# A change to a kernel

A Trainium2 kernel in raw Bass. Each change is traced through the code before it is run; then its result is given, and at the end why.

## The inputs

The reference program's inputs, by name, type and shape:

~~~text
L0_attn_x: float32 [1, 2048, 128]
L0_attn_Wq: float32 [128, 128]
L0_attn_bq: float32 [128]
L0_attn_Wk: float32 [128, 128]
L0_attn_bk: float32 [128]
L0_attn_Wv: float32 [128, 128]
L0_attn_bv: float32 [128]
L0_attn_Wo: float32 [128, 128]
L0_attn_bo: float32 [128]
L0_attn_Wpk: float32 [128, 128]
L0_attn_bpk: float32 [128]
L0_attn_Wpq: float32 [128, 128]
L0_attn_bpq: float32 [128]
L0_attn_rel_emb: float32 [128, 128]
L0_ffn_q_nw: float32 [255, 128]
L0_ffn_q_nb: float32 [255]
L0_ffn_q_w1: float32 [256, 128, 16]
L0_ffn_q_b1: float32 [256, 16]
L0_ffn_q_w2: float32 [256, 16, 128]
L0_ffn_q_b2: float32 [256, 128]
L0_ffn_k_nw: float32 [255, 128]
L0_ffn_k_nb: float32 [255]
L0_ffn_k_w1: float32 [256, 128, 16]
L0_ffn_k_b1: float32 [256, 16]
L0_ffn_k_w2: float32 [256, 16, 128]
L0_ffn_k_b2: float32 [256, 128]
L0_ffn_v_nw: float32 [255, 128]
L0_ffn_v_nb: float32 [255]
L0_ffn_v_w1: float32 [256, 128, 16]
L0_ffn_v_b1: float32 [256, 16]
L0_ffn_v_w2: float32 [256, 16, 128]
L0_ffn_v_b2: float32 [256, 128]
L0_ffn_f_nw: float32 [255, 128]
L0_ffn_f_nb: float32 [255]
L0_ffn_f_w1: float32 [256, 128, 16]
L0_ffn_f_b1: float32 [256, 16]
L0_ffn_f_w2: float32 [256, 16, 128]
L0_ffn_f_b2: float32 [256, 128]
L0_c: float32 [1, 128]
L0_wmod: float32 [128, 768]
~~~

## The kernel

This version passes the check below. Parts that the changes do not touch are left out, as marked.

~~~python
from contextlib import ExitStack
import numpy as np
import concourse.bass as bass
from concourse import mybir
ALU = mybir.AluOpType
ACT = mybir.ActivationFunctionType
AX = mybir.AxisListType
F32 = mybir.dt.float32
BF16 = mybir.dt.bfloat16
I32 = mybir.dt.int32
P = 128
D = 128
T = 2048
NT = T // P
BANK = 512
NB = T // BANK
H = 16
DK = D // H
SPAN = 64
R = 2 * SPAN
SCALE = float((3 * DK) ** -0.5)
# ... lines 22 to 24 left out
ROW_QK = len(PART_A) * DK
# ... lines 26 to 40 left out
    _, left, right = near_far(i)
    pieces = [(True, *left), (False, *right)]
    total = sum(b - a for _, a, b in pieces)
    size = total // FU
# ... lines 45 to 54 left out
FU = 4
# ... lines 56 to 58 left out
N_A = N_C2P + N_WIN + N_FAR + 1
RING = 3
# ... lines 61 to 64 left out
def setup_phase(nc, a, keep, scratch):
    x_nat, ident, modc, x_all = keep["x_nat"], keep["ident"], keep["modc"], None
    with ExitStack() as ctx:
        def sb(name, shape, dt=F32):
            return ctx.enter_context(nc.sbuf_tensor(name, shape, dt))
        def sem(name):
            return keep["semaphores"].enter_context(nc.semaphore(name))
# ... lines 72 to 100 left out
        mod_ps, xt_ps, pos_ps, qk_ps, aux_ps, v_ps, wo_ps = (
            sem(n) for n in ("mod_ps", "xt_ps", "pos_ps", "qk_ps", "aux_ps", "v_ps", "wo_ps"))
        xn_ok, hT_ok, pos_ok, q_ok, k_ok, ends_ok, wog_ok, v_ok, mod_ok = (
            sem(n) for n in ("xn_ok", "hT_ok", "pos_ok", "su_q_ok", "su_k_ok", "ends_ok", "wog_ok", "v_ok", "mod_ok"))
        ext_ok, q_parts, k_parts, k_left, aux_ok, aux_parts, stored = (
            sem(n) for n in ("ext_ok", "q_parts", "k_parts", "k_left", "aux_ok", "aux_parts", "stored"))
        var_ok, rstd_ok = sem("var_ok"), sem("rstd_ok")
        block = ctx.enter_context(nc.Block())
# ... lines 109 to 328 left out
def attention_phase(nc, keep, scratch):
    ident = keep["ident"]
    with ExitStack() as ctx:
        def sb(name, shape, dt=F32):
            return ctx.enter_context(nc.sbuf_tensor(name, shape, dt))
        def sem(name):
            return keep["semaphores"].enter_context(nc.semaphore(name))
        ring = ctx.enter_context(nc.psum_tensor("at_ring", [P, RING, BANK], F32))
        scores = ctx.enter_context(nc.psum_tensor("at_scores", [P, 2, 2, BANK], F32))
# ... lines 338 to 350 left out
        prob = sb("at_prob", [P, 4, 2 * BANK])
# ... lines 352 to 357 left out
        made, v_ok = sem("at_made"), sem("vh_ok")
# ... lines 359 to 361 left out
        score, exped, pv, ctx_kept = (sem(n) for n in ("score", "exped", "pv", "ctx_kept"))
        ctx_out = [sem("ctx_out0"), sem("ctx_out1")]
        block = ctx.enter_context(nc.Block())
# ... lines 365 to 380 left out
        def iterations(eng, run):
            run(0, 0, None, 1)
            run(1, 1, 0, 0)
            with eng.Fori(0, H // 2 - 2) as pair:
                run(2 * pair + 2, 0, 2 * pair + 1, 1)
                run(2 * pair + 3, 1, 2 * pair + 2, 0)
            run(H - 2, 0, H - 3, 1)
            run(H - 1, 1, H - 2, 0)
            run(None, 0, H - 1, 1)
# ... lines 390 to 470 left out
            def run(ha, pa, hb, pb):
                if ha is None:
                    return
                if not (isinstance(ha, int) and ha == 0):
                    mask_classes(ha)
                if not isinstance(ha, int) or ha > 1:
                    pool.wait_ge(pv, (ha - 1) * N_B)
                nc.gpsimd.tensor_copy(vh[:, pa, :, 0:DK], keep["v_all"][:, :, bass.ds(ha * DK, DK)]).then_inc(v_ok, 1)
            iterations(pool, run)
        @block.tensor
        def _(pe):
# ... lines 482 to 545 left out
            def scores_b(hb, pb, n):
                j, half = divmod(n, 2)
# ... lines 548 to 555 left out
                for b in range(2):
                    bank = scores[:, half, b, :]
                    i = first = 4 * (2 * half + b)
                    while i < first + 4:
# ... lines 560 to 574 left out
                        else:
# ... lines 576 to 578 left out
                            last = nc.tensor.matmul(bank[:, o:o + P * (e - i)],
                                                    (lb if i > j else rb)[:, pb, P * j:P * (j + 1)],
                                                    qb[:, pb, P * i:P * e], start=True, stop=True,
                                                    skip_group_check=True)
                            i = e
                last.then_inc(score, 1)
            def values_b(hb, pb, n):
                j, half = divmod(n, 2)
# ... lines 587 to 591 left out
                for b in range(2):
                    g = 2 * half + b
                    last = nc.tensor.matmul(ctx_ps[32 * g:32 * (g + 1), :], vh[:, pb, j, :],
                                            prob[:, n % 4, b * BANK:(b + 1) * BANK], start=(j == 0), stop=(j == NT - 1),
                                            skip_group_check=True)
                last.then_inc(pv, 1)
            def run(ha, pa, hb, pb):
                for kind, n in merged(ha, hb):
                    if kind == "a":
                        unit_a(ha, pa, n)
                    else:
                        scores_b(hb, pb, n)
                        if n > 1:
                            values_b(hb, pb, n - 2)
                if hb is not None:
                    values_b(hb, pb, N_B - 2)
                    values_b(hb, pb, N_B - 1)
            iterations(pe, run)
        @block.scalar
        def _(act):
            def run(ha, pa, hb, pb):
                for kind, n in merged(ha, hb):
# ... lines 614 to 621 left out
                    elif n < N_C2P:
                        act.wait_ge(unit, ha * (N_A - 1) + pos + 1)
                        half, qh, g = n // 4, n // 2 % 2, n % 2
# ... lines 625 to 639 left out
        def _(dve):
            nc.vector.memset(mx[:], -3.0e38).then_inc(cleared, 1)
            dve.wait_ge(cleared, 1)
            def run(ha, pa, hb, pb):
                if ha is not None:
# ... lines 645 to 664 left out
                    turned, left = ring[0:NT, (N_A - 1) % RING, 0:P], mleft[:, pa, :]
# ... lines 666 to 682 left out
    (step, _), _ = rows.ap
    return bass.AP(rows.tensor, rows.offset, [[1, CL], [step, DK], [1, TABW]])
def repeated(rows):
    (step, _), _ = rows.ap
# ... lines 687 to 690 left out
def output_phase(nc, keep, scratch):
    with ExitStack() as ctx:
        def sb(name, shape, dt=F32):
            return ctx.enter_context(nc.sbuf_tensor(name, shape, dt))
        def sem(name):
            return keep["semaphores"].enter_context(nc.semaphore(name))
        PART = T // DK
        ps = ctx.enter_context(nc.psum_tensor("ou_ps", [P, 8, BANK], F32))
        ctxT = sb("ou_ctxT", [P, T])
        den = sb("ou_den", [P, PART])
        spread = sb("ou_spread", [P, DK, H, DK])
        ones_row = sb("ou_ones", [1, P])
        loaded, made, inverse, bias_ps, biased, spread_ps, normed, out_ps, added = (
            sem(n) for n in ("ou_loaded", "ou_made", "inverse", "bias_ps", "ou_biased", "spread_ps", "normed",
                             "out_ps", "added"))
        block = ctx.enter_context(nc.Block())
        @block.sync
        def _(sp):
            den_src, ctx_src = scratch["ctx"][:, DK, :], scratch["ctx"][:, 0:DK, :]
            (head, _), (one, _) = den_src.ap
            sp.dma_start(den[:], bass.AP(den_src.tensor, den_src.offset, [[head, H], [PART * one, DK], [one, PART]])
                         ).then_inc(loaded, 16)
            for b in range(NB):
                cols = slice(b * BANK, (b + 1) * BANK)
                sp.dma_start(ctxT[:, cols], ctx_src[:, :, cols]).then_inc(loaded, 16)
        @block.gpsimd
        def _(pool):
            nc.gpsimd.memset(ones_row[:], 1.0).then_inc(made, 1)
            nc.gpsimd.memset(spread[:], 1.0).then_inc(made, 1)
            pool.wait_ge(made, 2)
            for n, sign in enumerate((1, -1)):
                nc.gpsimd.affine_select(out=spread[:], in_=spread[:], compare_op=ALU.is_ge, fill=0.0, base=0,
                                        pattern=[[-sign, DK], [-sign * DK, H], [0, DK]], channel_multiplier=sign
                                        ).then_inc(made, 1)
                pool.wait_ge(made, 3 + n)
        @block.tensor
        def _(pe):
# ... lines 728 to 731 left out
            for c in range(DK):
                b, half = divmod(c, 2)
# ... lines 734 to 746 left out
        def _(dve):
            dve.wait_ge(bias_ps, 1)
            nc.vector.tensor_tensor(keep["x_nat"][:], keep["x_nat"][:], ps[:, 4:5, 0:D].to_broadcast([P, NT, D]), ALU.add
                                    ).then_inc(biased, 1)
# ... lines 751 to 763 left out
NODES = 2 ** DEPTH - 1
LEAVES = 2 ** DEPTH
LW = 16
W1, W2, B1, B2 = 0, LW * D, 2 * LW * D, 2 * LW * D + LW
LEAF_ROW = B2 + D
SCALE_F = float(D ** -0.5)
def norm_phase(nc, a, keep):
    x_nat, ident, modc = keep["x_nat"], keep["ident"], keep["modc"]
    xf, xfT = keep["xf"], keep["xfT"]
    with ExitStack() as ctx:
        def sb(name, shape, dt=F32):
            return ctx.enter_context(nc.sbuf_tensor(name, shape, dt))
        def sem(name):
            return keep["semaphores"].enter_context(nc.semaphore(name))
# ... lines 778 to 784 left out
        rows_ps, vec, var_ok, rstd_ok, pooled, turned = (
            sem(n) for n in ("rows_ps", "no_vec", "no_var_ok", "no_rstd_ok", "pooled", "turned"))
        xf_ok, xfT_ok, nodes_in = sem("xf_ok"), sem("xfT_ok"), sem("nodes_in")
        block = ctx.enter_context(nc.Block())
        @block.sync
        def _(sp):
            nodes, n_loads = keep["nodes"], 0
            for n, tree in enumerate("qkvf"):
                sp.dma_start(nodes["nw"][:, n, :], a[f"{tree}_nwT"]).then_inc(nodes_in, 16)
                for c, size in enumerate(NODE_CHUNK):
                    sp.dma_start(nodes["nb"][0:size, n, c:c + 1], a[f"{tree}_nb"][c * P:c * P + size, :]
                                 ).then_inc(nodes_in, 16)
            for c, size in enumerate(NODE_CHUNK):
                sp.dma_start(nodes["paths"][0:size, c, :], a["paths"][c * P:c * P + size, :]).then_inc(nodes_in, 16)
            sp.dma_start(nodes["turns"][:], a["turns"]).then_inc(nodes_in, 16)
            sp.dma_start(nodes["number"][:], a["number"]).then_inc(nodes_in, 16)
            sp.wait_ge(nodes_in, 16 * (3 * 4 + 4))
        @block.gpsimd
        def _(pool):
# ... lines 804 to 820 left out
        def _(pe):
            for n, col in enumerate((4, 3)):
                last = nc.tensor.matmul(ps[:, 0, n * D:(n + 1) * D], modc[:, col:col + 1].to_broadcast([P, P]),
                                        ident[:], start=True, stop=True)
            last.then_inc(rows_ps, 1)
            for t in range(NT):
                pe.wait_ge(xf_ok, t + 1)
                last = nc.tensor.transpose(ps[:, 4 + t // 4, t % 4 * P:(t % 4 + 1) * P], xf[:, t, :], ident[:])
                if t % 4 == 3:
                    last.then_inc(turned, 1)
        @block.vector
        def _(dve):
# ... lines 833 to 838 left out
            def statistics(x, r):
                for t in range(NT):
                    ins = nc.vector.bn_stats(stats[:, t, :], x[:, t, :])
                step(ins)
                for t in range(NT):
                    ins = nc.vector.bn_aggr(mv[:, r, t, :], stats[:, t, :])
# ... lines 845 to 849 left out
            for t in range(NT):
                ins = nc.vector.tensor_scalar(h2[:, t, :], x_nat[:, t, :], mv[:, 0, t, 0:1], rstd[:, 0, t:t + 1],
# ... lines 852 to 863 left out
SLOTS = 4
NODE_CHUNK = (P, NODES - P)
def leaves_phase(nc, a, trees, keep, out=None):
    tag, N = trees[0], len(trees)
    ident, x, srcT, nodes, leaf = keep["ident"], keep["xf"], keep["xfT"], keep["nodes"], keep["leaf"]
    tree_no = ["qkvf".index(tree) for tree in trees]
    assert NT == SLOTS * NB and BANK == SLOTS * P
    with ExitStack() as ctx:
        def sb(name, shape, dt=F32):
            return ctx.enter_context(nc.sbuf_tensor(f"le_{tag}_{name}", shape, dt))
        def sem(name):
            return keep["semaphores"].enter_context(nc.semaphore(f"le_{tag}_{name}"))
# ... lines 876 to 878 left out
        ROUTE, NAMED = SLOTS, SLOTS + 2
        BACK = SLOTS
        rows = sb("rows", [P, SLOTS, LEAF_ROW])
        index = sb("index", [P, SLOTS], I32)
        prod1 = sb("prod1", [P, LW, D])
        prod2 = sb("prod2", [P, SLOTS, LW, D])
        hid = sb("hid", [P, SLOTS, 3, LW])
        went = sb("went", [P, 2, BANK], BF16)
        hit = sb("hit", [P, 2, BANK], BF16)
        if out is not None:
            mixT = sb("mixT", [P, SLOTS, D])
            outs = sb("outs", [P, SLOTS, D])
        gathered, summed, kept = sems("gathered"), sems("summed"), sems("kept")
        if out is not None:
            finished, stored = sems("finished"), sems("stored")
            back = sem("back")
        indexed, asked, multiplied, reduced, biased, active, scaled, b2_read = (
            sem(n) for n in ("indexed", "asked", "multiplied", "reduced", "biased", "active", "scaled", "b2_read"))
        logits, decided, counted, found, named, routed = (
            sem(n) for n in ("logits", "decided", "counted", "found", "named", "routed"))
        block = ctx.enter_context(nc.Block())
        def lots(eng, run, first=None):
# ... lines 901 to 914 left out
        def _(pool):
            def run(n, k, uses, _lot, _next):
                pool.wait_ge(routed, uses + 1)
                for s in range(SLOTS):
                    pool.wait_ge(scaled, SLOTS * uses + s + 1)
                    pool.wait_ge(b2_read, SLOTS * uses + s + 1)
                    nc.gpsimd.tensor_copy(index[:, s:s + 1], leaf[:, tree_no[n], bass.ds(tile_of(k, s), 1)]
                                          ).then_inc(indexed, 1)
                    pool.wait_ge(indexed, SLOTS * uses + s + 1)
                    pool.sem_inc(asked, 1)
                    nc.gpsimd.indirect_dma_start(rows[:, s, :], None, a[f"{trees[n]}_leaves"],
                                                 bass.IndirectOffsetOnAxis(ap=index[:, s:s + 1], axis=0)
                                                 ).then_inc(gathered[s], 16)
            lots(pool, run)
        @block.vector
        def _(dve):
            def decide(n, lot):
                dve.wait_ge(logits, lot + 1)
                for c, size in enumerate(NODE_CHUNK):
                    nc.vector.tensor_scalar(went[0:size, c, :], ps[0:size, ROUTE + c, :],
                                            nodes["nb"][0:size, tree_no[n], c:c + 1], 0.0, ALU.add, ALU.is_gt
                                            ).then_inc(decided, 1)
            def find(lot):
                dve.wait_ge(counted, lot + 1)
                for c in range(2):
                    nc.vector.tensor_scalar(hit[:, c, :], ps[:, ROUTE + c, :], nodes["turns"][:, c:c + 1], None,
                                            ALU.is_equal).then_inc(found, 1)
            def keep_leaves(n, b, lot):
                dve.wait_ge(named, lot + 1)
                nc.vector.tensor_copy(leaf[:, tree_no[n], bass.ds(SLOTS * b, SLOTS)], ps[:, NAMED, 0:SLOTS]
                                      ).then_inc(routed, 1)
# ... lines 946 to 949 left out
            def hidden(n, k, uses, s):
                row, item = rows[:, s, :], SLOTS * uses + s
                dve.wait_ge(gathered[s], 16 * uses + 16)
                nc.vector.tensor_tensor(prod1[:], row[:, W1:W2].rearrange("p (l d) -> p l d", d=D),
                                        x[:, bass.ds(tile_of(k, s), 1), :].to_broadcast([P, LW, D]), ALU.mult
                                        ).then_inc(multiplied, 1)
                dve.wait_ge(multiplied, item + 1)
                nc.vector.tensor_reduce(hid[:, s, 0, :], prod1[:], AX.X, ALU.add).then_inc(reduced, 1)
                dve.wait_ge(reduced, item + 1)
                nc.vector.tensor_tensor(hid[:, s, 1, :], hid[:, s, 0, :], row[:, B1:B2], ALU.add).then_inc(biased, 1)
                if out is None:
                    dve.wait_ge(biased, item + 1)
                    nc.vector.tensor_scalar(hid[:, s, 2, :], hid[:, s, 1, :], 0.0, None, ALU.max).then_inc(active, 1)
            def run(n, k, uses, lot, nxt):
                hidden(n, k, uses, 0)
                hidden(n, k, uses, 1)
                if nxt is not None:
                    decide(nxt, lot)
                hidden(n, k, uses, 2)
                if nxt is not None:
                    find(lot)
                hidden(n, k, uses, 3)
                if nxt is not None:
                    keep_leaves(nxt, k, lot)
            lots(dve, run, first)
        @block.scalar
        def _(act):
            act.sem_inc(scaled, SLOTS)
            for s in range(SLOTS):
                act.sem_inc(kept[s], 1)
                if out is not None:
                    act.sem_inc(finished[s], 1)
                    act.sem_inc(stored[s], 1)
            def scale(uses, s):
                item = SLOTS * uses + s
                if out is not None:
                    act.wait_ge(biased, item + 1)
                    nc.scalar.activation(hid[:, s, 2, :], hid[:, s, 1, :], ACT.Gelu).then_inc(active, 1)
                act.wait_ge(active, item + 1)
                for l in range(LW):
                    ins = nc.scalar.mul(prod2[:, s, l, :], rows[:, s, W2 + l * D:W2 + (l + 1) * D],
                                        hid[:, s, 2, l:l + 1])
                ins.then_inc(scaled, 1)
            def keep_sum(n, k, uses, s):
                act.wait_ge(summed[s], uses + 1)
                if out is not None:
                    nc.scalar.mul(mixT[:, s, :], ps[:, s, 0:D], keep["modc"][:, 5:6]).then_inc(kept[s], 1)
                else:
                    nc.scalar.copy(keep["qkvT"][:, n, bass.ds(tile_of(k, s) * P, P)], ps[:, s, 0:D]
                                   ).then_inc(kept[s], 1)
            def finish(uses, s):
                act.wait_ge(back, SLOTS * uses + s + 1)
                act.wait_ge(stored[s], 16 * uses + 1)
                nc.scalar.copy(outs[:, s, :], ps[:, BACK + s, 0:D]).then_inc(finished[s], 1)
# ... lines 1004 to 1012 left out
            def run(n, k, uses, _lot, _next):
                for s in range(SLOTS):
                    scale(uses, s)
                    end_of(n, k, uses, s)
                if out is None:
                    keep_sum(n, k, uses, SLOTS - 1)
# ... lines 1019 to 1024 left out
        def _(pe):
            pe.sem_inc(b2_read, SLOTS)
            def decide(n, b, lot):
                if not (isinstance(lot, int) and lot == 0):
                    pe.wait_ge(found, 2 * lot)
                for c, size in enumerate(NODE_CHUNK):
                    last = nc.tensor.matmul(ps[0:size, ROUTE + c, :], nodes["nw"][:, tree_no[n], c * P:c * P + size],
                                            srcT[:, bass.ds(b * BANK, BANK)], start=True, stop=True)
                last.then_inc(logits, 1)
            def count(lot):
                pe.wait_ge(decided, 2 * (lot + 1))
                for c in range(2):
                    for m, size in enumerate(NODE_CHUNK):
                        last = nc.tensor.matmul(ps[:, ROUTE + c, :], nodes["paths"][0:size, m, c * P:(c + 1) * P],
                                                went[0:size, m, :], start=(m == 0), stop=(m == 1))
                last.then_inc(counted, 1)
            def name(lot):
                pe.wait_ge(found, 2 * (lot + 1))
                if not (isinstance(lot, int) and lot == 0):
                    pe.wait_ge(routed, lot)
                for s in range(SLOTS):
                    for c in range(2):
                        last = nc.tensor.matmul(ps[:, NAMED, s:s + 1], hit[:, c, s * P:(s + 1) * P],
                                                nodes["number"][:, c:c + 1], start=(c == 0), stop=(c == 1),
                                                skip_group_check=True)
                last.then_inc(named, 1)
            def first(b):
                decide(0, b, b)
                count(b)
                name(b)
            def total(k, uses, s):
                item = SLOTS * uses + s
                pe.wait_ge(gathered[s], 16 * uses + 16)
                pe.wait_ge(kept[s], uses + 1)
                o = ps[:, s, 0:D]
                nc.tensor.matmul(o, rows[:, s, B2:B2 + D], ident[:], is_transpose=True, start=True, stop=False
                                 ).then_inc(b2_read, 1)
                pe.wait_ge(scaled, SLOTS + item + 1)
                for l in range(LW):
                    end = nc.tensor.matmul(o, prod2[:, s, l, :], ident[:], is_transpose=True, start=False,
                                           stop=(out is None and l == LW - 1))
                if out is not None:
                    end = nc.tensor.matmul(o, ident[:], keep["xfT"][:, bass.ds(tile_of(k, s) * P, P)],
                                           start=False, stop=True)
                end.then_inc(summed[s], 1)
            def turn_back(k, uses, s):
                pe.wait_ge(kept[s], uses + 2)
                pe.wait_ge(finished[s], uses + 1)
                o = ps[:, BACK + s, 0:D]
                nc.tensor.matmul(o, mixT[:, s, :], ident[:], is_transpose=True, start=True, stop=False)
                nc.tensor.matmul(o, ident[:], keep["x_nat"][:, bass.ds(tile_of(k, s), 1), :].rearrange("p a d -> p (a d)"),
                                 start=False, stop=True).then_inc(back, 1)
            def run(n, k, uses, lot, nxt):
                if nxt is not None:
                    decide(nxt, k, lot)
                for s in range(SLOTS):
                    total(k, uses, s)
                    if out is not None and s >= 1:
                        turn_back(k, uses, s - 1)
                    elif out is not None and not (isinstance(k, int) and k == 0):
                        turn_back(k - 1, uses - 1, SLOTS - 1)
                    if nxt is not None and s == 0:
                        count(lot)
                    if nxt is not None and s == 1:
                        name(lot)
            lots(pe, run, first)
            if out is not None:
                turn_back(NB - 1, NB - 1, SLOTS - 1)
        if out is not None:
            @block.sync
            def _(sp):
                def run(n, k, uses, _lot, _next):
                    for s in range(SLOTS):
                        sp.wait_ge(finished[s], uses + 2)
                        sp.dma_start(out[0, bass.ds(tile_of(k, s) * P, P), :], outs[:, s, :]).then_inc(stored[s], 16)
# ... lines 1100 to 1142 stand in the diff
                if g >= 2:
                    pe.wait_ge(v_ok, g - 1)
                for s in range(4):
                    t = 4 * g + s
# ... lines 1147 to 1241 stand in the diff
            return ctx.enter_context(nc.sbuf_tensor(name, shape, dt))
        keep["xf"] = sb("xf", [P, NT, D])
        keep["xfT"] = sb("xfT", [P, T])
        keep["qkvT"] = sb("qkvT", [P, 3, T])
        keep["leaf"] = sb("leaf", [P, 4, NT], I32)
        keep["nodes"] = {
            "nw": sb("nodes_nw", [P, 4, NODES]),
            "nb": sb("nodes_nb", [P, 4, 2]),
            "paths": sb("nodes_paths", [P, 2, LEAVES], BF16),
            "turns": sb("nodes_turns", [P, 2]),
            "number": sb("nodes_number", [P, 2], BF16),
# ... lines 1253 to 1260 stand in the diff
            return ctx.enter_context(nc.sbuf_tensor(name, shape, dt))
        keep = {
            "semaphores": ctx,
            "x_nat": sb("x_nat", [P, NT, D]),
            "ident": sb("ident", [P, P]),
            "modc": sb("modc", [P, 8]),
            "woT": sb("woT", [P, D]),
            "bo_row": sb("bo_row", [1, D]),
        }
        scratch = {
            "ext": nc.dram_tensor("ext_scratch", [2, P, EXT], F32, kind="Internal").ap(),
            "qk": nc.dram_tensor("qk_scratch", [2, P, T], F32, kind="Internal").ap(),
            "qst": nc.dram_tensor("q_stack", [H, ROW_M, T], BF16, kind="Internal").ap(),
            "klst": nc.dram_tensor("k_left_stack", [H, ROWS, T], BF16, kind="Internal").ap(),
            "krst": nc.dram_tensor("k_right_stack", [H, ROWS - ROW_QK, T], BF16, kind="Internal").ap(),
            "ctx": nc.dram_tensor("context", [H, DK + 1, T], F32, kind="Internal").ap(),
        }
        with ExitStack() as inner:
            keep["v_all"] = inner.enter_context(nc.sbuf_tensor("v_all", [P, NT, D], F32))
            setup_phase(nc, a, keep, scratch)
            attention_phase(nc, keep, scratch)
        output_phase(nc, keep, scratch)
        feed_forward_phase(nc, a, keep, out)
_OUT = (1, T, D)
def path_constants():
    paths = np.zeros((NODES, LEAVES), np.float32)
    turns = np.zeros((LEAVES, 1), np.float32)
    for leaf in range(LEAVES):
        for level in range(DEPTH):
            right = leaf >> (DEPTH - 1 - level) & 1
            paths[2 ** level - 1 + (leaf >> (DEPTH - level)), leaf] = 1 if right else -1
            turns[leaf] += right
    number = np.arange(LEAVES, dtype=np.float32).reshape(2, P).T
    return paths, np.ascontiguousarray(turns.reshape(2, P).T), np.ascontiguousarray(number)
def kernel(**inputs):
    import concourse.bacc as _bacc
    import ml_dtypes as _ml
    from concourse.bass_utils import run_bass_kernel_spmd as _run
    def given(name):
        return np.asarray(inputs[f"L0_{name}"])
    lay = {"x": given("attn_x"), "wmod": given("wmod"), "Wo": given("attn_Wo")}
    for w in ("Wq", "Wk", "Wv", "Wpk", "Wpq"):
        lay[w + "T"] = given("attn_" + w).T
    lay["relT"] = given("attn_rel_emb").T
    lay["relT_rev"] = given("attn_rel_emb")[::-1].T
    lay["c"] = given("c").reshape(D, 1)
    for b in ("bq", "bk", "bpk", "bpq", "bo"):
        lay[b] = given("attn_" + b).reshape(D, 1)
    lay["bv"] = given("attn_bv").reshape(1, D)
    for tree in "qkvf":
        w1, b1, w2, b2 = (given(f"ffn_{tree}_{n}") for n in ("w1", "b1", "w2", "b2"))
        lay[f"{tree}_leaves"] = np.concatenate(
            [w1.transpose(0, 2, 1).reshape(LEAVES, LW * D), w2.reshape(LEAVES, LW * D), b1, b2], axis=1)
        lay[f"{tree}_nwT"] = given(f"ffn_{tree}_nw").T
        lay[f"{tree}_nb"] = given(f"ffn_{tree}_nb").reshape(NODES, 1)
    paths, turns, number = path_constants()
    lay["paths"], lay["turns"], lay["number"] = paths.astype(_ml.bfloat16), turns, number.astype(_ml.bfloat16)
    nc = _bacc.Bacc("TRN2", target_bir_lowering=False, num_devices=1)
    arrays, a = {}, {}
    for name, value in lay.items():
        arrays[f"in_{name}"] = value = np.ascontiguousarray(value)
        a[name] = nc.dram_tensor(f"in_{name}", value.shape, mybir.dt.from_np(value.dtype), kind="ExternalInput").ap()
# ... lines 1323 to 1326 left out
~~~

## The check

Each version is built for the chip and then run in the instruction-level simulator with its race detector on. The run must end, and the outputs must be finite and agree with the reference within bounds. A version can fail by a data race, a semaphore race, a deadlock, NaN or inf, wrong values, a read of memory that it has not written, or a refusal by the build. The simulator fills memory that was never written with NaN and refuses most reads of bytes that still belong to an earlier tile.

## Change 1, to the kernel above

~~~diff
--- before.py
+++ after.py
@@ -1100,43 +1100,91 @@
                 lots(sp, run)
                 for s in range(SLOTS):
                     sp.wait_ge(stored[s], 16 * NB + 1)
-def attend_phase(nc, keep):
-    ident, qkvT, xf, xfT = keep["ident"], keep["qkvT"], keep["xf"], keep["xfT"]
+NS = 3
+def mix_phase(nc, a, keep, out):
+    ident, qkvT, xf, xfT, nodes = keep["ident"], keep["qkvT"], keep["xf"], keep["xfT"], keep["nodes"]
+    MIX, ROUTE, HIDDEN, SCALE, END = 1, 2, 4, 5, 6
+    F = 3
     with ExitStack() as ctx:
         def sb(name, shape, dt=F32):
-            return ctx.enter_context(nc.sbuf_tensor(f"fa_{name}", shape, dt))
+            return ctx.enter_context(nc.sbuf_tensor(f"mi_{name}", shape, dt))
         def sem(name):
-            return keep["semaphores"].enter_context(nc.semaphore(f"fa_{name}"))
-        scores = ctx.enter_context(nc.psum_tensor("fa_scores", [P, NB, BANK], F32))
-        turn = ctx.enter_context(nc.psum_tensor("fa_turn", [P, 2, BANK], F32))
-        mixed = ctx.enter_context(nc.psum_tensor("fa_mixed", [P, 2, BANK], F32))
+            return keep["semaphores"].enter_context(nc.semaphore(f"mi_{name}"))
+        scores = ctx.enter_context(nc.psum_tensor("mi_scores", [P, NB, BANK], F32))
+        turn = ctx.enter_context(nc.psum_tensor("mi_turn", [P, 2, BANK], F32))
+        mixed = ctx.enter_context(nc.psum_tensor("mi_mixed", [P, BANK], F32))
+        leaf_sum, leaf_back, y_ps = (mixed[:, n * D:(n + 1) * D] for n in range(3))
+        routing = ctx.enter_context(nc.psum_tensor("mi_routing", [P, BANK], F32))
+        yT_ps, count_ps, node_ps, named_ps = (routing[:, 0:P], routing[:, 0:2 * P], routing[:, P:3 * P],
+                                              routing[:, 3 * P:3 * P + 1])
         v = sb("v", [P, NT, D])
-        q = sb("q", [P, 2, P])
-        prob = sb("prob", [P, 2, T])
-        probT = sb("probT", [P, 2, NT, P])
-        top = sb("top", [P, 2, 4])
-        den = sb("den", [P, 2, 2])
-        v_ps, v_ok, q_ok, scored, half_max, max_ok, neg_ok, exped, turned, kept_act, kept_dve, mixed_ok, inv_ok, y_ok = (
-            sem(n) for n in ("v_ps", "v_ok", "q_ok", "scored", "half_max", "max_ok", "neg_ok", "exped", "turned",
-                             "kept_act", "kept_dve", "mixed", "inv_ok", "y_ok"))
-        yT_ps, yT_ok = sem("yT_ps"), sem("yT_ok")
+        q = sb("q", [P, NS, P])
+        prob = sb("prob", [P, NS, T])
+        probT = sb("probT", [P, NT, P])
+        top = sb("top", [P, NS, 4])
+        den = sb("den", [P, NS, 2])
+        went = sb("went", [P, 2, P], BF16)
+        hit = sb("hit", [P, 2, P], BF16)
+        index = sb("index", [P, NS], I32)
+        rows = sb("rows", [P, NS, LEAF_ROW])
+        b2 = sb("b2", [P, NS, D])
+        prod1 = sb("prod1", [P, LW, D])
+        prod2 = sb("prod2", [P, NS, LW, D])
+        hid = sb("hid", [P, NS, 3, LW])
+        mixT = sb("mixT", [P, NS, D])
+        outs = sb("outs", [P, NS, D])
+        v_ps, v_ok = sem("v_ps"), sem("v_ok")
+        q_ok, scored, half_max, max_ok, neg_ok, exped = (
+            sem(n) for n in ("q_ok", "scored", "half_max", "max_ok", "neg_ok", "exped"))
+        turned, kept_act, kept_dve, mixed_ok, inv_ok, y_ok = (
+            sem(n) for n in ("turned", "kept_act", "kept_dve", "mixed_ok", "inv_ok", "y_ok"))
+        yT_turned, yT_kept, logits, decided, counted, found, named, routed, asked = (
+            sem(n) for n in ("yT_turned", "yT_kept", "logits", "decided", "counted", "found", "named", "routed",
+                             "asked"))
+        multiplied, reduced, biased, active, scaled, b2_kept = (
+            sem(n) for n in ("multiplied", "reduced", "biased", "active", "scaled", "b2_kept"))
+        summed, sum_kept, back, finished = (sem(n) for n in ("summed", "sum_kept", "back", "finished"))
+        gathered, stored = ([sem(f"{n}{s}") for s in range(NS)] for n in ("gathered", "stored"))
         block = ctx.enter_context(nc.Block())
-        def iterations(eng, run):
-            run(0, 0, None, 1)
-            with eng.Fori(0, NT // 2 - 1) as pair:
-                run(2 * pair + 1, 1, 2 * pair, 0)
-                run(2 * pair + 2, 0, 2 * pair + 1, 1)
-            run(NT - 1, 1, NT - 2, 0)
-            run(None, 0, NT - 1, 1)
+        def steps(eng, run):
+            for c in range(END):
+                run(0, c)
+            whole = (NT - END) // NS
+            with eng.Fori(0, whole) as g:
+                for c in range(END, END + NS):
+                    run(g, c)
+            for c in range(END + NS * whole, NT + END):
+                run(0, c)
+        def tile(g, c, stage):
+            t = c - stage
+            if isinstance(g, int) and not 0 <= t < NT:
+                return None, None
+            return NS * g + t, t % NS
+        def uses(g, c, stage):
+            return g + (c - stage) // NS
         @block.gpsimd
         def _(pool):
-            def run(i, p, _j, _p):
-                if i is None:
-                    return
-                if not isinstance(i, int) or i > 1:
-                    pool.wait_ge(scored, NB * (i - 1))
-                nc.gpsimd.tensor_copy(q[:, p, :], qkvT[:, 0, bass.ds(i * P, P)]).then_inc(q_ok, 1)
-            iterations(pool, run)
+            def run(g, c):
+                i, p = tile(g, c, 0)
+                if i is not None:
+                    if c >= NS:
+                        pool.wait_ge(scored, NB * (i - NS + 1))
+                    nc.gpsimd.tensor_copy(q[:, p, :], qkvT[:, 0, bass.ds(i * P, P)]).then_inc(q_ok, 1)
+                i, p = tile(g, c, ROUTE)
+                if i is not None:
+                    pool.wait_ge(routed, i + 1)
+                    if c - ROUTE >= NS:
+                        pool.wait_ge(scaled, i - NS + 1)
+                        pool.wait_ge(b2_kept, i - NS + 1)
+                    pool.sem_inc(asked, 1)
+                    nc.gpsimd.indirect_dma_start(rows[:, p, :], None, a["f_leaves"],
+                                                 bass.IndirectOffsetOnAxis(ap=index[:, p:p + 1], axis=0)
+                                                 ).then_inc(gathered[p], 16)
+                i, p = tile(g, c, HIDDEN)
+                if i is not None:
+                    pool.wait_ge(gathered[p], 16 * uses(g, c, HIDDEN) + 16)
+                    nc.gpsimd.tensor_copy(b2[:, p, :], rows[:, p, B2:B2 + D]).then_inc(b2_kept, 1)
+            steps(pool, run)
         @block.tensor
         def _(pe):
             for g in range(4):
@@ -1147,95 +1195,225 @@
                     last = nc.tensor.transpose(turn[:, g % 2, s * P:(s + 1) * P], qkvT[:, 2, t * P:(t + 1) * P], ident[:])
                 last.then_inc(v_ps, 1)
             pe.wait_ge(v_ok, 4)
-            def run(i, p, j, pj):
+            def score(i, p, half):
+                for b in (2 * half, 2 * half + 1):
+                    nc.tensor.matmul(scores[:, b, :], q[:, p, :], qkvT[:, 1, b * BANK:(b + 1) * BANK],
+                                     start=True, stop=True).then_inc(scored, 1)
+            def turn_group(j, p, g):
+                if g >= 2:
+                    pe.wait_ge(kept_act, 2 * j + g - 1)
+                elif not (isinstance(j, int) and j == 0):
+                    pe.wait_ge(kept_dve, 2 * j)
+                for s in range(4):
+                    t = 4 * g + s
+                    last = nc.tensor.transpose(turn[:, g % 2, s * P:(s + 1) * P], prob[:, p, t * P:(t + 1) * P], ident[:])
+                last.then_inc(turned, 1)
+            def mix_group(j, g):
+                pe.wait_ge(kept_act if g < 2 else kept_dve, 2 * j + g % 2 + 1)
+                for s in range(4):
+                    t = 4 * g + s
+                    last = nc.tensor.matmul(y_ps, probT[:, t, :], v[:, t, :], start=(t == 0), stop=(t == NT - 1),
+                                            skip_group_check=True)
+                if g == 3:
+                    last.then_inc(mixed_ok, 1)
+            def run(g, c):
+                i, p = tile(g, c, 0)
+                j, pj = tile(g, c, MIX)
+                r, _pr = tile(g, c, ROUTE)
+                e, pe_ = tile(g, c, END)
                 if i is not None:
                     pe.wait_ge(q_ok, i + 1)
-                    pe.wait_ge(exped, i)
-                    for b in range(NB):
-                        nc.tensor.matmul(scores[:, b, :], q[:, p, :], qkvT[:, 1, b * BANK:(b + 1) * BANK],
-                                         start=True, stop=True).then_inc(scored, 1)
+                    if c >= 1:
+                        pe.wait_ge(exped, i)
+                    score(i, p, 0)
+                if e is not None:
+                    if r is not None:
+                        pe.wait_ge(y_ok, r + 1)
+                    elif e >= 1:
+                        pe.wait_ge(finished, e)
+                    pe.wait_ge(scaled, e + 1)
+                    pe.wait_ge(b2_kept, e + 1)
+                    for l in range(LW):
+                        nc.tensor.matmul(leaf_sum, prod2[:, pe_, l, :], ident[:], is_transpose=True,
+                                         start=(l == 0), stop=False, skip_group_check=True)
+                    nc.tensor.matmul(leaf_sum, b2[:, pe_, :], ident[:], is_transpose=True, start=False, stop=False,
+                                     skip_group_check=True)
+                    nc.tensor.matmul(leaf_sum, ident[:], xfT[:, bass.ds(e * P, P)], start=False, stop=True,
+                                     skip_group_check=True).then_inc(summed, 1)
+                if r is not None:
+                    pe.wait_ge(y_ok, r + 1)
+                    if c - ROUTE >= 1:
+                        pe.wait_ge(routed, r)
+                    nc.tensor.transpose(yT_ps, xf[:, bass.ds(r, 1), :].rearrange("p a d -> p (a d)"), ident[:]
+                                        ).then_inc(yT_turned, 1)
+                if i is not None:
+                    score(i, p, 1)
+                if r is not None:
+                    pe.wait_ge(yT_kept, r + 1)
+                    for m, size in enumerate(NODE_CHUNK):
+                        last = nc.tensor.matmul(node_ps[0:size, m * P:(m + 1) * P], nodes["nw"][:, F, m * P:m * P + size],
+                                                xfT[:, bass.ds(r * P, P)], start=True, stop=True, skip_group_check=True)
+                    last.then_inc(logits, 1)
                 if j is not None:
                     pe.wait_ge(exped, j + 1)
-                    for g in range(4):
-                        if g < 2:
-                            pe.wait_ge(kept_dve, 2 * j)
-                        else:
-                            pe.wait_ge(kept_act, 2 * j + g - 1)
-                        for s in range(4):
-                            t = 4 * g + s
-                            last = nc.tensor.transpose(turn[:, g % 2, s * P:(s + 1) * P], prob[:, pj, t * P:(t + 1) * P],
-                                                       ident[:])
-                        last.then_inc(turned, 1)
-                    pe.wait_ge(y_ok, j)
-                    for t in range(NT):
-                        if t % 4 == 0:
-                            g = t // 4
-                            pe.wait_ge(kept_act if g < 2 else kept_dve, 2 * j + g % 2 + 1)
-                        last = nc.tensor.matmul(mixed[:, pj, 0:D], probT[:, pj, t, :], v[:, t, :],
-                                                start=(t == 0), stop=(t == NT - 1))
-                    last.then_inc(mixed_ok, 1)
-            iterations(pe, run)
-            for g in range(4):
-                pe.wait_ge(y_ok, NT)
-                for s in range(4):
-                    t = 4 * g + s
-                    last = nc.tensor.transpose(scores[:, g, s * P:(s + 1) * P], xf[:, t, :], ident[:])
-                last.then_inc(yT_ps, 1)
+                    turn_group(j, pj, 0)
+                    turn_group(j, pj, 1)
+                if e is not None:
+                    pe.wait_ge(sum_kept, e + 1)
+                    nc.tensor.matmul(leaf_back, mixT[:, pe_, :], ident[:], is_transpose=True, start=True, stop=False,
+                                     skip_group_check=True)
+                    nc.tensor.matmul(leaf_back, ident[:],
+                                     keep["x_nat"][:, bass.ds(e, 1), :].rearrange("p a d -> p (a d)"),
+                                     start=False, stop=True, skip_group_check=True).then_inc(back, 1)
+                if r is not None:
+                    pe.wait_ge(decided, 2 * r + 2)
+                    for n in range(2):
+                        for m, size in enumerate(NODE_CHUNK):
+                            last = nc.tensor.matmul(count_ps[:, n * P:(n + 1) * P],
+                                                    nodes["paths"][0:size, m, n * P:(n + 1) * P], went[0:size, m, :],
+                                                    start=(m == 0), stop=(m == 1), skip_group_check=True)
+                    last.then_inc(counted, 1)
+                if j is not None:
+                    turn_group(j, pj, 2)
+                    if e is not None:
+                        pe.wait_ge(finished, e + 1)
+                    elif c - MIX >= 1:
+                        pe.wait_ge(y_ok, j)
+                    mix_group(j, 0)
+                    turn_group(j, pj, 3)
+                    mix_group(j, 1)
+                if r is not None:
+                    pe.wait_ge(found, 2 * r + 2)
+                    for m in range(2):
+                        last = nc.tensor.matmul(named_ps, hit[:, m, :], nodes["number"][:, m:m + 1],
+                                                start=(m == 0), stop=(m == 1), skip_group_check=True)
+                    last.then_inc(named, 1)
+                if j is not None:
+                    mix_group(j, 2)
+                    mix_group(j, 3)
+            steps(pe, run)
         @block.scalar
         def _(act):
-            def run(i, p, j, pj):
+            for s in range(NS):
+                act.sem_inc(stored[s], 16)
+            def scale(k, p, ls):
+                for l in ls:
+                    ins = nc.scalar.mul(prod2[:, p, l, :], rows[:, p, W2 + l * D:W2 + (l + 1) * D],
+                                        hid[:, p, 2, l:l + 1])
+                if ls[-1] == LW - 1:
+                    ins.then_inc(scaled, 1)
+            def run(g, c):
+                i, p = tile(g, c, 0)
+                j, _pj = tile(g, c, MIX)
+                r, _pr = tile(g, c, ROUTE)
+                k, pk = tile(g, c, SCALE)
+                e, pe_ = tile(g, c, END)
+                if k is not None:
+                    act.wait_ge(biased, k + 1)
+                    nc.scalar.activation(hid[:, pk, 2, :], hid[:, pk, 1, :], ACT.Gelu).then_inc(active, 1)
+                    act.wait_ge(active, k + 1)
+                    scale(k, pk, range(LW // 2))
+                if r is not None:
+                    act.wait_ge(yT_turned, r + 1)
+                    nc.scalar.copy(xfT[:, bass.ds(r * P, P)], yT_ps).then_inc(yT_kept, 1)
+                if e is not None:
+                    act.wait_ge(summed, e + 1)
+                    nc.scalar.mul(mixT[:, pe_, :], leaf_sum, keep["modc"][:, 5:6]).then_inc(sum_kept, 1)
+                if k is not None:
+                    scale(k, pk, range(LW // 2, LW))
                 if j is not None:
-                    for g in range(2):
-                        act.wait_ge(turned, 4 * j + g + 1)
-                        if g == 0:
-                            act.wait_ge(mixed_ok, j)
-                        nc.scalar.copy(probT[:, pj, 4 * g:4 * g + 4, :].rearrange("p s q -> p (s q)"), turn[:, g, :]
+                    for n in range(2):
+                        act.wait_ge(turned, 4 * j + n + 1)
+                        nc.scalar.copy(probT[:, 4 * n:4 * n + 4, :].rearrange("p s q -> p (s q)"), turn[:, n, :]
                                        ).then_inc(kept_act, 1)
+                if e is not None:
+                    act.wait_ge(back, e + 1)
+                    act.wait_ge(stored[pe_], 16 * uses(g, c, END) + 16)
+                    nc.scalar.copy(outs[:, pe_, :], leaf_back).then_inc(finished, 1)
                 if i is not None:
                     act.wait_ge(neg_ok, i + 1)
-                    if not isinstance(i, int) or i > 1:
-                        act.wait_ge(turned, 4 * (i - 1))
-                        act.wait_ge(y_ok, i - 1)
+                    if c >= NS:
+                        act.wait_ge(turned, 4 * (i - NS + 1))
+                        act.wait_ge(y_ok, i - NS + 1)
                     nc.scalar.activation(prob[:, p, :], scores[:].rearrange("p b k -> p (b k)"), ACT.Exp,
                                          bias=top[:, p, 3:4], scale=SCALE_F, accum_out=den[:, p, 0:1]).then_inc(exped, 1)
-            iterations(act, run)
+            steps(act, run)
         @block.vector
         def _(dve):
             for g in range(4):
                 dve.wait_ge(v_ps, g + 1)
                 nc.vector.tensor_copy(v[:, 4 * g:4 * g + 4, :].rearrange("p s d -> p (s d)"), turn[:, g % 2, :]
                                       ).then_inc(v_ok, 1)
-            def run(i, p, j, pj):
+            def top_of(i, p, half):
+                dve.wait_ge(scored, NB * i + 2 * half + 2)
+                nc.vector.tensor_reduce(top[:, p, half:half + 1], scores[:, 2 * half:2 * half + 2, :], AX.XY,
+                                        ALU.max).then_inc(half_max, 1)
+            def run(g, c):
+                i, p = tile(g, c, 0)
+                j, pj = tile(g, c, MIX)
+                r, pr = tile(g, c, ROUTE)
+                h, ph = tile(g, c, HIDDEN)
+                if h is not None:
+                    dve.wait_ge(gathered[ph], 16 * uses(g, c, HIDDEN) + 16)
+                    nc.vector.tensor_tensor(prod1[:], rows[:, ph, W1:W2].rearrange("p (l d) -> p l d", d=D),
+                                            xf[:, bass.ds(h, 1), :].to_broadcast([P, LW, D]), ALU.mult
+                                            ).then_inc(multiplied, 1)
                 if i is not None:
-                    if not isinstance(i, int) or i > 1:
-                        dve.wait_ge(exped, i - 1)
-                    for half in range(2):
-                        dve.wait_ge(scored, NB * i + 2 * half + 2)
-                        nc.vector.tensor_reduce(top[:, p, half:half + 1], scores[:, 2 * half:2 * half + 2, :], AX.XY,
-                                                ALU.max).then_inc(half_max, 1)
+                    if c >= NS:
+                        dve.wait_ge(exped, i - NS + 1)
+                    top_of(i, p, 0)
+                if h is not None:
+                    dve.wait_ge(multiplied, h + 1)
+                    nc.vector.tensor_reduce(hid[:, ph, 0, :], prod1[:], AX.X, ALU.add).then_inc(reduced, 1)
+                if i is not None:
+                    top_of(i, p, 1)
+                if h is not None:
+                    dve.wait_ge(reduced, h + 1)
+                    nc.vector.tensor_tensor(hid[:, ph, 1, :], hid[:, ph, 0, :], rows[:, ph, B1:B2], ALU.add
+                                            ).then_inc(biased, 1)
+                if i is not None:
                     dve.wait_ge(half_max, 2 * i + 2)
                     nc.vector.tensor_tensor(top[:, p, 2:3], top[:, p, 0:1], top[:, p, 1:2], ALU.max).then_inc(max_ok, 1)
                     dve.wait_ge(max_ok, i + 1)
                     nc.vector.tensor_scalar(top[:, p, 3:4], top[:, p, 2:3], -SCALE_F, None, ALU.mult).then_inc(neg_ok, 1)
+                if r is not None:
+                    dve.wait_ge(logits, r + 1)
+                    for m, size in enumerate(NODE_CHUNK):
+                        nc.vector.tensor_scalar(went[0:size, m, :], node_ps[0:size, m * P:(m + 1) * P],
+                                                nodes["nb"][0:size, F, m:m + 1], 0.0, ALU.add, ALU.is_gt
+                                                ).then_inc(decided, 1)
+                    dve.wait_ge(counted, r + 1)
+                    for m in range(2):
+                        nc.vector.tensor_scalar(hit[:, m, :], count_ps[:, m * P:(m + 1) * P], nodes["turns"][:, m:m + 1],
+                                                None, ALU.is_equal).then_inc(found, 1)
                 if j is not None:
-                    for g in range(2, 4):
-                        dve.wait_ge(turned, 4 * j + g + 1)
-                        if g == 2:
-                            dve.wait_ge(mixed_ok, j)
-                        nc.vector.tensor_copy(probT[:, pj, 4 * g:4 * g + 4, :].rearrange("p s q -> p (s q)"),
-                                              turn[:, g - 2, :]).then_inc(kept_dve, 1)
-                    dve.wait_ge(exped, j + 1)
+                    for n in range(2, 4):
+                        dve.wait_ge(turned, 4 * j + n + 1)
+                        nc.vector.tensor_copy(probT[:, 4 * n:4 * n + 4, :].rearrange("p s q -> p (s q)"),
+                                              turn[:, n - 2, :]).then_inc(kept_dve, 1)
+                if r is not None:
+                    dve.wait_ge(named, r + 1)
+                    if c - ROUTE >= NS:
+                        dve.wait_ge(gathered[pr], 16 * uses(g, c, ROUTE))
+                    nc.vector.tensor_copy(index[:, pr:pr + 1], named_ps).then_inc(routed, 1)
+                if j is not None:
                     nc.vector.reciprocal(den[:, pj, 1:2], den[:, pj, 0:1]).then_inc(inv_ok, 1)
                     dve.wait_ge(inv_ok, j + 1)
                     dve.wait_ge(mixed_ok, j + 1)
-                    tile = xf[:, bass.ds(j, 1), :].rearrange("p a d -> p (a d)")
-                    nc.vector.scalar_tensor_tensor(out=tile, in0=mixed[:, pj, 0:D], scalar=den[:, pj, 1:2], in1=tile,
+                    y = xf[:, bass.ds(j, 1), :].rearrange("p a d -> p (a d)")
+                    nc.vector.scalar_tensor_tensor(out=y, in0=y_ps, scalar=den[:, pj, 1:2], in1=y,
                                                    op0=ALU.mult, op1=ALU.add).then_inc(y_ok, 1)
-            iterations(dve, run)
-            for g in range(4):
-                dve.wait_ge(yT_ps, g + 1)
-                nc.vector.tensor_copy(xfT[:, g * BANK:(g + 1) * BANK], scores[:, g, :]).then_inc(yT_ok, 1)
-            dve.wait_ge(yT_ok, 4)
+            steps(dve, run)
+        @block.sync
+        def _(sp):
+            def run(g, c):
+                e, pe_ = tile(g, c, END)
+                if e is not None:
+                    sp.wait_ge(finished, e + 1)
+                    sp.dma_start(out[0, bass.ds(e * P, P), :], outs[:, pe_, :]).then_inc(stored[pe_], 16)
+            steps(sp, run)
+            for s in range(NS):
+                sp.wait_ge(stored[s], 16 + 16 * len(range(s, NT, NS)))
 def feed_forward_phase(nc, a, keep, out):
     with ExitStack() as ctx:
         def sb(name, shape, dt=F32):
@@ -1253,8 +1431,7 @@
         }
         norm_phase(nc, a, keep)
         leaves_phase(nc, a, ("q", "k", "v"), keep)
-        attend_phase(nc, keep)
-        leaves_phase(nc, a, ("f",), keep, out)
+        mix_phase(nc, a, keep, out)
 def adaln_block(nc, a, out):
     with ExitStack() as ctx:
         def sb(name, shape, dt=F32):
~~~

### Trace

1. The diff, in order.
- `attend_phase` becomes `mix_phase`, a pipeline with stage offsets MIX 1, ROUTE 2, HIDDEN 4, SCALE 5, END 6. PSUM is `scores` 4 banks, `turn` 2, `mixed` 1 (three 128-column parts), `routing` 1.
- SBUF: three-slot `q`, `prob`, `top`, `den`, `rows`, `b2`, `prod2`, `hid`, `mixT`, `outs`, `index`; single `probT`, `prod1`, `went`, `hit`.
- `steps`, `tile` and `uses` replace `iterations`.
- GpSimd: q copy, gather, copy of `b2`. TensorE: scores, leaf sum, routing, attention mix. ScalarE: gelu, products, copies, exp. VectorE: maxima, routing, hidden layer, y. Sync: stores.
- `feed_forward_phase` calls `mix_phase` in place of two phases.

2. Index ranges. `whole = (NT - END) // NS` = 10 // 3 = 3. Steps are c = 0..5, then g = 0..2 with c = 6, 7, 8 (effective 6..14), then 15..21. In the loop every stage is live: i = 6..14, e = 0..8. `uses` gives (tile // 3) and `t % NS` gives the slot, for both forms. `elif e >= 1` is reached only with an integer, since r exists throughout the loop. Indices agree.

3. Space and names. PSUM is 4 + 2 + 1 + 1 = 8 banks, exactly full. SBUF: about 55 KiB kept, plus roughly 50 KiB of `rows`, 24 of `prob`, 24 of `prod2`, 8 each of `v`, `probT`, `prod1`, and small ones: about 184 KiB, clear of the 208 KiB. Semaphores fall in number: 39 new ones against a larger removed set. `f_leaves` is laid out by `kernel`; `nodes` is loaded in `norm_phase`. No GpSimd instruction touches PSUM.

4. `mixed` bank: can a `start=True` or a reader meet an open group? The Trainium skill's PSUM page says `first_mm` clears bits over the whole bank for the written quadrants. On TensorE the order in a step is the whole leaf_sum group, the whole leaf_back group, then mix groups 0..3, so only one group is open at a time. Readers: at c = 10, leaf_sum waits `y_ok` >= r + 1 = 9, which covers y of tile 8 from step 9. leaf_back waits `sum_kept`; mix_group 0 waits `finished, e + 1`. At c = 18, r is None and `finished, 12` is awaited; y of tile 15 was covered at c = 17 by `y_ok` 16. Closed.

5. `routing` bank: yT is read by ScalarE, and `yT_kept` precedes the node matmuls; `decided` 2r + 2 precedes count; `found` 2r + 2 precedes name; `routed, r` precedes the next transpose. The overlap of `count_ps` with `node_ps` columns 128..255 comes after both `decided` increments. Closed.

6. `turn` and the single `probT`. Group 0 waits `kept_dve` 2j, group 2 waits `kept_act` 2j + 1, group 3 waits 2j + 2. ScalarE overwrites `probT` of tile j - 1 after `turned` 4j + 1; those transposes follow mix_group(j - 1, 3) on TensorE, whose matmuls complete in program order by the skill's TensorE page. Closed by that order.

7. `scores`, `prob`, `top`, `den`, `q`. Score i waits `exped, i`. `exp` waits `turned` 4(i - 2) and `y_ok` i - 2, covering tile i - 3 in the slot. `top` waits `exped` i - 2; `q` waits `scored` 4(i - 2). The waits for `prob`, `top`, `den` and `q` match distance three; `scores` is single, and `exped, i` covers tile i - 1.

8. Deadlock question. At step c GpSimd waits `scaled` r - 2, meaning tile c - 5, which ScalarE finishes in step c after `yT_turned` and `summed`; TensorE emits those using `scaled` of tile c - 6 from the step before. `decided` comes after `neg_ok` on VectorE, which needs score half 1, issued before the TensorE wait. `kept_dve` comes before the `named` wait, and `found` before `turned` 4j + 3. The q copy of step c stands before the GpSimd route wait. No cycle appears.

9. `rows`, `hid`, `prod1`, `prod2`, `index`, `mixT`. A gather into a slot waits `scaled` and `b2_kept` of the tile three earlier; `scaled` follows `biased`, so the VectorE reads are covered. A write of `hid` follows `gathered`, which inherits that `scaled` wait. ScalarE writes `prod2` of tile c - 5 over tile c - 8 after its own `summed` wait in an earlier step. `prod1` is guarded by `reduced`. `index` waits `gathered[pr]` at 16 * uses. `mixT` follows `back`. Closed.

10. `b2`. The writer is `nc.gpsimd.tensor_copy(b2[:, p, :], rows[:, p, B2:B2 + D])` at stage 4; the reader is `nc.tensor.matmul(leaf_sum, b2[:, pe_, :], ...)` at stage 6. At step c the write is tile c - 4 and replaces tile c - 7, which TensorE reads in step c - 1. Does GpSimd wait for that read? Its waits are only `scored`, `routed`, `scaled`, `b2_kept` and `gathered`; `summed` is never awaited by it.
Middle trip, c = 10: tile 6 over tile 3, read at step 9. In the same step GpSimd waited `routed, r + 1` with r = 8, incremented after name(8) of TensorE step 10, later in TensorE order than step 9. Ordered, though only through the routing stage.

11. The same pair in the drain, where ROUTE stops at r = 15 (c = 17).
- c = 17: tile 13 in slot 1 over tile 10, read at step 16; `routed` 16 orders it.
- c = 18: r is None. Tile 14 in slot 2 over tile 11, read at step 17 before name(15); the earlier `routed` 16 still orders it.
- c = 19: `tile(0, 19, 4)` gives i = 15, p = 0. The write replaces tile 12, read by TensorE at step 18 (e = 12). The only wait at this step is `gathered[0]` >= 16 * 5 + 16 = 96.

12. Is there an indirect order at c = 19? The gather of tile 15 was issued at GpSimd step 17 after `routed` 16, `scaled` 13 and `b2_kept` 13. `routed` 16 comes from the end of TensorE step 17, before step 18. `scaled` 13 is the product of tile 12, which the leaf sum itself needs beforehand; it does not show that the sum was done. `b2_kept` 13 is the old write. TensorE at step 18 waits `finished` 12, `scaled` 13, `b2_kept` 13 and nothing that GpSimd needs later. Conversely its `b2_kept, e + 1` = 13 does not hold off write 16. The read of `b2[:, 0, :]` for tile 12 and the write for tile 15 are therefore unordered.

13. Remaining places. `outs`: `stored[pe_]` is awaited at 16 * uses + 16, with the initial 16 from ScalarE, and the final waits use 6, 5, 5 stores per slot; consistent. `xf` read in the hidden stage is ordered through `gathered`, `routed`, and TensorE's `y_ok` wait. `xfT` follows `yT_kept`.

14. Weighing. One fault stands: the last `b2` copy may overwrite slot 0 while TensorE still has to read tile 12's bias. The gather's latency may let the values come out right, but no semaphore orders the two accesses, so the race detector should report it on any schedule. Nothing found would fail the build or hang earlier. The forecast is a data race on `b2` in the drain.

Verdict before the run: it fails with a data race (chance of passing: 7 in 100).

### Result

The version was refused by the build.

~~~text
AssertionError: a register-held lhsT / LDWEIGHTS address is not supported with float32 operands
  line 1188, in mix_phase: @block.tensor
  line 1294, in _: steps(pe, run)
  line 1155, in steps: run(g, c)
  line 1247, in run: nc.tensor.transpose(yT_ps, xf[:, bass.ds(r, 1), :].rearrange("p a d -> p (a d)"), ident[:]
~~~

## Trying a fix

The build rejects a float32 stationary operand at a register-held address. Line 1155 is the `run(g, c)` inside `Fori`, where `tile` returns `NS * g + t`; line 1247 is the transpose of `xf[:, bass.ds(r, 1), :]`, the data being the stationary side. Change 1 set it off by moving this transpose into the loop. The other stationary operands printed in `mix_phase` use constants or the static slot; `xfT` and `x_nat` stand on the moving side. The repair here is to give the y tile a static slot. VectorE can write y there directly, and the hidden layer can read it too, so no extra copy or semaphore is needed. The build also hid the unordered `b2` pair of steps 11 and 12; GpSimd gets the missing `summed` wait.

~~~diff
--- before.py
+++ after.py
@@ -1134,4 +1134,5 @@
         mixT = sb("mixT", [P, NS, D])
         outs = sb("outs", [P, NS, D])
+        yt = sb("yt", [P, NS, D])
         v_ps, v_ok = sem("v_ps"), sem("v_ok")
         q_ok, scored, half_max, max_ok, neg_ok, exped = (
@@ -1184,4 +1185,6 @@
                 if i is not None:
                     pool.wait_ge(gathered[p], 16 * uses(g, c, HIDDEN) + 16)
+                    if c - HIDDEN >= NS:
+                        pool.wait_ge(summed, i - NS + 1)
                     nc.gpsimd.tensor_copy(b2[:, p, :], rows[:, p, B2:B2 + D]).then_inc(b2_kept, 1)
             steps(pool, run)
@@ -1220,5 +1223,5 @@
                 i, p = tile(g, c, 0)
                 j, pj = tile(g, c, MIX)
-                r, _pr = tile(g, c, ROUTE)
+                r, pr = tile(g, c, ROUTE)
                 e, pe_ = tile(g, c, END)
                 if i is not None:
@@ -1245,5 +1248,5 @@
                     if c - ROUTE >= 1:
                         pe.wait_ge(routed, r)
-                    nc.tensor.transpose(yT_ps, xf[:, bass.ds(r, 1), :].rearrange("p a d -> p (a d)"), ident[:]
+                    nc.tensor.transpose(yT_ps, yt[:, pr, :], ident[:]
                                         ).then_inc(yT_turned, 1)
                 if i is not None:
@@ -1357,5 +1360,5 @@
                     dve.wait_ge(gathered[ph], 16 * uses(g, c, HIDDEN) + 16)
                     nc.vector.tensor_tensor(prod1[:], rows[:, ph, W1:W2].rearrange("p (l d) -> p l d", d=D),
-                                            xf[:, bass.ds(h, 1), :].to_broadcast([P, LW, D]), ALU.mult
+                                            yt[:, ph:ph + 1, :].to_broadcast([P, LW, D]), ALU.mult
                                             ).then_inc(multiplied, 1)
                 if i is not None:
@@ -1402,5 +1405,5 @@
                     dve.wait_ge(mixed_ok, j + 1)
                     y = xf[:, bass.ds(j, 1), :].rearrange("p a d -> p (a d)")
-                    nc.vector.scalar_tensor_tensor(out=y, in0=y_ps, scalar=den[:, pj, 1:2], in1=y,
+                    nc.vector.scalar_tensor_tensor(out=yt[:, pj, :], in0=y_ps, scalar=den[:, pj, 1:2], in1=y,
                                                    op0=ALU.mult, op1=ALU.add).then_inc(y_ok, 1)
             steps(dve, run)
~~~

The transpose now has a static address in every trip. Rewriting a `yt` slot three tiles later follows `mixed_ok`, which comes after the old transpose on TensorE, and `multiplied`, which ends the old hidden read. `yt` adds 1.5 KiB per partition to about 184. The `summed` wait asks for tile i - 3, summed one step earlier, so it closes no cycle. The main risk is another fault that the build refusal hid. Chance of passing: 77 in 100.

The patched version passed the check.

The run confirms the patch, though not on a chip: it cures the refusal by giving the tile a fixed slot and keeps the pipeline, for 1.5 KiB per partition. `xf` no longer receives y. The `summed` wait closes c = 19; where `routed` already orders the pair, at other steps, it repeats that order, and the loop trips at c = 6 skip it. No run tested it alone, so it is not proven.

## Why change 1 failed

The deciding rule comes from the message: this builder wants a fixed address for a float32 stationary operand. Before the change, `attend_phase` transposed `xf[:, t, :]` in an unrolled Python loop, so the address was fixed.

For `b2`, a slot may be rewritten once its reader's increment has been awaited; `b2_kept` counts the writer. In `leaves_phase` the reading matmul itself increments `b2_read`, and the next gather waits for it.

On a chip. The build refuses this version, so no program exists and nothing reaches a chip.

The trace in hindsight. No step visited the transpose's operand. Step 3 checked space, names and GpSimd against PSUM, but no operand's address. Step 5 followed yT through its semaphores alone, so step 14's "Nothing found would fail the build" rested on an unmade check. The printed code held a hint: on TensorE, `leaves_phase` puts `bass.ds` in moving operands only, with fixed slots such as `rows[:, s, B2:B2 + D]` as stationary ones. That pattern shows where to look; the rule itself came with the message.

Steps 10 to 12 recount correctly, but the refusal came first, so the race they forecast was never run. The patched version waits for `summed` 13 before it copies tile 15 into `b2` slot 0. Its pass agrees with that reading and does not prove it, since no run left this wait out.

To carry over. When an unrolled TensorE instruction moves into a register loop, check which operand carries the register offset: this builder refuses it for a float32 stationary operand, the transpose's input included, while the moving operands of this kernel have it.
